# Mamba plus routed-expert kernel: expert weights fetched before token lists, per-block routing counts, reordered work around the conditional tail

A Trainium2 kernel in Tile, reviewed for correctness before it was run.

## The reference

~~~python
import numpy as np
import jax
import jax.numpy as jnp
def _softmax(x, axis=-1):
    return jax.nn.softmax(x, axis=axis)
def _gelu(x):
    return jax.nn.gelu(x, approximate=True)
def _silu(x):
    return jax.nn.silu(x)
def _sigmoid(x):
    return jax.nn.sigmoid(x)
def _layernorm(x, axis=-1, eps=1e-05):
    m = jnp.mean(x, axis=axis, keepdims=True)
    v = jnp.var(x, axis=axis, keepdims=True)
    return (x - m) / jnp.sqrt(v + eps)
def _scatter_add(tgt, idx, src, axis=0):
    return tgt.at[idx].add(src)
def _segment_sum(src, seg, n):
    return jax.ops.segment_sum(src, seg, n)
kernel_name = 'mk_seq_postln_d1_jaxref_r4_a0e41a'
def setup_inputs(seed: int=0):
    np.random.seed(seed)
    _w = jnp.asarray
    def _L0_attn_setup():
        import jax, jax.numpy as jnp
        import numpy as np
        D_MODEL, D_STATE, D_CONV, EXPAND = (256, 16, 4, 2)
        D_INNER = EXPAND * D_MODEL
        BATCH, SEQ = (2, 1024)
        key = jax.random.key(seed)
        ks = jax.random.split(key, 6)
        s = 0.02
        return {'input_tensor': jax.random.normal(ks[0], (BATCH, SEQ, D_MODEL), jnp.float32), 'W_in': jax.random.normal(ks[1], (D_MODEL, 2 * D_INNER), jnp.float32) * s, 'conv_w': jax.random.normal(ks[2], (D_INNER, 1, D_CONV), jnp.float32) * s, 'conv_b': jnp.zeros((D_INNER,), jnp.float32), 'W_x': jax.random.normal(ks[3], (D_INNER, 2 * D_STATE + 1), jnp.float32) * s, 'A_log': jnp.log(jnp.arange(1, D_STATE + 1, dtype=jnp.float32)), 'D_param': jnp.ones((D_INNER,), jnp.float32), 'W_out': jax.random.normal(ks[4], (D_INNER, D_MODEL), jnp.float32) * s}
    _L0_attn_in = _L0_attn_setup()
    def _L0_ffn_setup():
        import jax, jax.numpy as jnp
        import numpy as np
        D_MODEL, D_FF, N_EXP = (256, 1024, 8)
        key = jax.random.key(seed)
        ks = jax.random.split(key, 8)
        s = lambda fan_in: 1.0 / np.sqrt(fan_in)
        x = jax.random.normal(ks[0], (4, 512, D_MODEL), dtype=jnp.float32)
        Wr = jax.random.uniform(ks[1], (N_EXP, D_MODEL), jnp.float32, -s(D_MODEL), s(D_MODEL))
        br = jax.random.uniform(ks[2], (N_EXP,), jnp.float32, -s(D_MODEL), s(D_MODEL))
        W1 = jax.random.uniform(ks[3], (N_EXP, D_FF, D_MODEL), jnp.float32, -s(D_MODEL), s(D_MODEL))
        b1 = jax.random.uniform(ks[4], (N_EXP, D_FF), jnp.float32, -s(D_MODEL), s(D_MODEL))
        W2 = jax.random.uniform(ks[5], (N_EXP, D_MODEL, D_FF), jnp.float32, -s(D_FF), s(D_FF))
        b2 = jax.random.uniform(ks[6], (N_EXP, D_MODEL), jnp.float32, -s(D_FF), s(D_FF))
        return {'x': x, 'Wr': Wr, 'br': br, 'W1': W1, 'b1': b1, 'W2': W2, 'b2': b2}
    _L0_ffn_in = _L0_ffn_setup()
    _d = {'L0_attn_input_tensor': _L0_attn_in['input_tensor'], 'L0_attn_W_in': _L0_attn_in['W_in'], 'L0_attn_conv_w': _L0_attn_in['conv_w'], 'L0_attn_conv_b': _L0_attn_in['conv_b'], 'L0_attn_W_x': _L0_attn_in['W_x'], 'L0_attn_A_log': _L0_attn_in['A_log'], 'L0_attn_D_param': _L0_attn_in['D_param'], 'L0_attn_W_out': _L0_attn_in['W_out'], 'L0_ffn_Wr': _L0_ffn_in['Wr'], 'L0_ffn_br': _L0_ffn_in['br'], 'L0_ffn_W1': _L0_ffn_in['W1'], 'L0_ffn_b1': _L0_ffn_in['b1'], 'L0_ffn_W2': _L0_ffn_in['W2'], 'L0_ffn_b2': _L0_ffn_in['b2']}
    _x0 = _d['L0_attn_input_tensor']
    _d['L0_attn_input_tensor'] = jax.random.normal(jax.random.fold_in(jax.random.key(seed), 1), (1, 4096, 256), dtype=_x0.dtype)
    del _x0
    return _d
def reference(L0_attn_input_tensor, L0_attn_W_in, L0_attn_conv_w, L0_attn_conv_b, L0_attn_W_x, L0_attn_A_log, L0_attn_D_param, L0_attn_W_out, L0_ffn_Wr, L0_ffn_br, L0_ffn_W1, L0_ffn_b1, L0_ffn_W2, L0_ffn_b2):
    def _L0_attn_ref(input_tensor, W_in, conv_w, conv_b, W_x, A_log, D_param, W_out):
        import jax, jax.numpy as jnp
        import numpy as np
        D_MODEL, D_STATE, D_CONV, EXPAND = (256, 16, 4, 2)
        D_INNER = EXPAND * D_MODEL
        BATCH, SEQ = (2, 1024)
        b, seq, _ = input_tensor.shape
        n = D_STATE
        xz = input_tensor @ W_in
        conv_in, gated = (xz[..., :D_INNER], xz[..., D_INNER:])
        y = jax.lax.conv_general_dilated(conv_in.transpose(0, 2, 1), conv_w, window_strides=(1,), padding=[(D_CONV - 1, 0)], dimension_numbers=('NCH', 'OIH', 'NCH'), feature_group_count=D_INNER) + conv_b[None, :, None]
        convolved = jax.nn.silu(y.transpose(0, 2, 1))
        x_dbl = convolved @ W_x
        delta = jax.nn.softplus(x_dbl[..., :1])
        Bm = x_dbl[..., 1:1 + n]
        Cm = x_dbl[..., 1 + n:]
        A = -jnp.exp(A_log)
        deltaA = jnp.exp(delta * A)
        deltaBx = delta * Bm * convolved[..., :n]
        def step(h, inp):
            dA, dBx, c = inp
            h = dA * h + dBx
            return (h, jnp.sum(h * c, axis=-1))
        h0 = jnp.zeros((b, n), convolved.dtype)
        _, ys = jax.lax.scan(step, h0, (deltaA.transpose(1, 0, 2), deltaBx.transpose(1, 0, 2), Cm.transpose(1, 0, 2)))
        ssm_out = ys.T[:, :, None]
        skip_out = ssm_out + convolved * D_param
        gated_out = skip_out * jax.nn.silu(gated)
        return gated_out @ W_out
    def _L0_ffn_ref(x, Wr, br, W1, b1, W2, b2):
        import jax, jax.numpy as jnp
        import numpy as np
        D_MODEL, D_FF, N_EXP = (256, 1024, 8)
        B, S, D = x.shape
        xf = x.reshape(-1, D)
        logits = xf @ Wr.T + br
        expert_idx = jnp.argmax(logits, axis=-1)
        h = jax.nn.relu(jnp.einsum('td,efd->etf', xf, W1) + b1[:, None, :])
        y = jnp.einsum('etf,edf->etd', h, W2) + b2[:, None, :]
        out = y[expert_idx, jnp.arange(xf.shape[0])]
        return out.reshape(B, S, D)
    x = L0_attn_input_tensor
    x = _layernorm(x + _L0_attn_ref(x, L0_attn_W_in, L0_attn_conv_w, L0_attn_conv_b, L0_attn_W_x, L0_attn_A_log, L0_attn_D_param, L0_attn_W_out), axis=-1)
    x = _layernorm(x + _L0_ffn_ref(x, L0_ffn_Wr, L0_ffn_br, L0_ffn_W1, L0_ffn_b1, L0_ffn_W2, L0_ffn_b2), axis=-1)
    return x
_drawn_inputs = setup_inputs
def setup_inputs(seed=0):
    import zlib
    import numpy as np
    out = dict(_drawn_inputs(seed))
    spreads = {'L0_attn_conv_b': (0.0, 0.354), 'L0_attn_D_param': (1.0, 0.6)}
    factors = {'L0_attn_W_in': 3.15,
     'L0_attn_conv_w': 8.0,
     'L0_attn_W_x': 8.0,
     'L0_attn_A_log': 8.0,
     'L0_attn_W_out': 2.937,
     'L0_ffn_b1': 4.035,
     'L0_ffn_b2': 3.17}
    for name, (base, spread) in spreads.items():
        noise = np.random.default_rng([zlib.crc32(name.encode()), seed]).standard_normal(out[name].shape)
        drawn = base * np.exp(spread * noise) if base else spread * noise
        out[name] = jnp.asarray(drawn.astype(out[name].dtype))
    for name, factor in factors.items():
        out[name] = (out[name] * factor).astype(out[name].dtype)
    return out
~~~

## The kernel before

This version passed the check below.

~~~python
from contextlib import ExitStack
import concourse.bass as bass
import concourse.tile as tile
from concourse import mybir
from concourse._compat import with_exitstack
from concourse.masks import make_identity
F32 = mybir.dt.float32
I32 = mybir.dt.int32
BF16 = mybir.dt.bfloat16
F16 = mybir.dt.float16
AF = mybir.ActivationFunctionType
ALU = mybir.AluOpType
AX = mybir.AxisListType
PSUM = bass.MemoryType.PSUM
DRAM = bass.MemoryType.DRAM
P = 128
T, D = 4096, 256
DI, NS, KC = 512, 16, 4
NE, FF = 8, 1024
TB = 512
NB = T // TB
JT = TB // P
NT = T // P
DC = D // P
CC = DI // P
FC = FF // P
NSB = (T + NE * (P - 1)) // P
EARLY = {n: -(-(n * TB - NE * (P - 1)) // P) for n in (3, 5, 6)}
SURE = 37
AHEAD = 2
EPS = 1e-5
Q, H = 32, 64
OFF = 2 * NE * T
XW = 2 * NS + 1
O2 = DC * FF
OB = O2 + FC * D
OC = OB + FC
WROW = OC + D
RD, RB, RC = 0, 32, 64
NR = RC + NS
LOG_TERMS = 7
@with_exitstack
def mamba_moe(
    ctx: ExitStack,
    tc: tile.TileContext,
    x: bass.AP,
    xT: bass.AP,
    W_in: bass.AP,
    conv_w: bass.AP,
    conv_b: bass.AP,
    W_x: bass.AP,
    A_log: bass.AP,
    D_param: bass.AP,
    W_out: bass.AP,
    W_outT: bass.AP,
    WrT: bass.AP,
    br: bass.AP,
    experts: bass.AP,
    out: bass.AP,
):
    nc = tc.nc
    ctx.enter_context(tc.manual_schedule(engines={mybir.EngineType.PE}))
    const = ctx.enter_context(tc.tile_pool(name="const", bufs=1))
    dram = ctx.enter_context(tc.tile_pool(name="dram", bufs=1, space=DRAM))
    ps = ctx.enter_context(tc.tile_pool(name="ps", bufs=3, space=PSUM))
    a2 = ctx.enter_context(tc.tile_pool(name="a2", bufs=2))
    a3 = ctx.enter_context(tc.tile_pool(name="a3", bufs=3))
    def bank(tag, name, bufs=None):
        return ps.tile([P, 512], F32, tag=tag, name=name, bufs=bufs)
    x1d = dram.tile([T + 1, D], F32, name="x1d")
    st = {}
    def load(i):
        xTb = a2.tile([P, DC, TB], F32, tag="xTb", name=f"xTb{i}")
        at = slice(i * TB, (i + 1) * TB)
        if i == 0:
            nc.sync.dma_start(xTb[:, 0, :], xT[0:P, at])
            nc.scalar.dma_start(xTb[:, 1, :], xT[P : 2 * P, at])
        else:
            nc.sync.dma_start(xTb, xT[:, at].rearrange("(c p) t -> p c t", p=P))
        xb = a2.tile([P, JT, D + NE], F32, tag="xb", name=f"xb{i}")
        st[i] = {"xTb": xTb, "xb": xb}
    def load_rows(i):
        nc.sync.dma_start(
            st[i]["xb"][:, :, 0:D], x[i * TB : (i + 1) * TB, :].rearrange("(j p) d -> p j d", p=P)
        )
    load(0)
    win = const.tile([P, DC, 2 * DI], F32, name="win")
    for at in (slice(0, DI), slice(DI, 2 * DI)):
        nc.sync.dma_start(win[:, 0, at], W_in[0:P, at])
        nc.scalar.dma_start(win[:, 1, at], W_in[P : 2 * P, at])
        if at.start == 0:
            cw = const.tile([P, CC, KC], F32, name="cw")
            nc.scalar.dma_start(cw, conv_w.rearrange("(c p) k -> p c k", p=P))
            cb = const.tile([P, CC], F32, name="cb")
            nc.sync.dma_start(cb, conv_b)
    wx = const.tile([P, CC, H], F32, name="wx")
    nc.vector.memset(wx, 0.0)
    nc.scalar.dma_start(wx[:, :, 0:XW], W_x.rearrange("(c p) n -> p c n", p=P))
    al = const.tile([NS, 1], F32, name="al")
    nc.scalar.dma_start(al, A_log)
    dp = const.tile([P, CC], F32, name="dp")
    nc.scalar.dma_start(dp, D_param)
    wout = const.tile([P, CC, D + NE], F32, name="wout")
    nc.scalar.dma_start(wout[:, :, 0:D], W_out.rearrange("(c p) d -> p c d", p=P))
    wr = const.tile([P, DC, Q], F32, name="wr")
    nc.vector.memset(wr, 0.0)
    nc.scalar.dma_start(wr[:, :, 0:NE], WrT.rearrange("(c p) e -> p c e", p=P))
    brb = const.tile([P, NE], F32, name="brb")
    nc.scalar.dma_start(brb, br.to_broadcast([P, NE]))
    ident = const.tile([P, P], F32, name="ident")
    make_identity(nc, ident)
    ones = const.tile([P, P], F32, name="ones")
    nc.gpsimd.memset(ones, 1.0)
    nega = const.tile([NS, 1], F32, name="nega")
    nc.scalar.activation(nega, al, AF.Exp)
    nc.vector.tensor_scalar(nega, nega, -1.0, None, ALU.mult)
    def iota(shape, pattern, base, channel, name, dtype=F32):
        t = const.tile(shape, dtype, name=name)
        nc.gpsimd.iota(
            t, pattern=pattern, base=base, channel_multiplier=channel,
            allow_small_or_imprecise_dtypes=True,
        )
        return t
    back = iota([P, NE], [[-1, NE]], NE, 0, "back")
    region = iota([P, NE], [[T, NE]], 0, 0, "region")
    part = iota([P, 1], [[0, 1]], 0, 1, "part")
    LH = NE * T // P // P
    lrow = iota([P, LH * P], [[P, LH * P]], 0, 0, "lrow", BF16)
    lcol = iota([P, P], [[1, P]], 0, 0, "lcol", BF16)
    prow = iota([P, LH], [[P * P, LH]], 0, P, "prow")
    blockno = iota([P, NSB], [[P, NSB]], 0, 0, "blockno")
    blockoff = iota([P, NSB], [[P, NSB]], OFF, 0, "blockoff")
    code = const.tile([P, NT], F32, name="code")
    for base, at in ((1, 0), (-T // 2, NT // 2)):
        nc.gpsimd.iota(
            code[:, at : at + NT // 2], pattern=[[P, NT // 2]], base=base, channel_multiplier=1,
            allow_small_or_imprecise_dtypes=True,
        )
    lists = const.tile([P, LH * P], F32, name="lists")
    nc.gpsimd.memset(lists, 0.0)
    nc.scalar.dma_start(x1d[T : T + 1, :], lists[0:1, 0:D])
    oneb = const.tile([P, P], BF16, name="oneb")
    nc.vector.tensor_copy(oneb, ones)
    trib = const.tile([P, P], BF16, name="trib")
    nc.gpsimd.affine_select(
        trib, oneb, pattern=[[1, P]], compare_op=ALU.is_gt, fill=0.0, base=0,
        channel_multiplier=-1,
    )
    ones8 = const.tile([P, NE], F32, name="ones8")
    nc.gpsimd.memset(ones8, 1.0)
    earlier = const.tile([P, NT + 1, NE], BF16, name="earlier")
    nc.gpsimd.memset(earlier, 0.0)
    def layernorm(pool, rows, n, done, name):
        mv = pool.tile([P, n, 2], F32, tag="mv", name=f"mv{name}")
        for j in range(n):
            st = pool.tile([P, 6], F32, tag="st", name=f"st{name}_{j}")
            nc.vector.bn_stats(st, rows[:, j, :])
            nc.vector.bn_aggr(mv[:, j, :], st)
        sd = pool.tile([P, n], F32, tag="sd", name=f"sd{name}")
        nc.vector.tensor_scalar(sd, mv[:, :, 1], EPS, None, ALU.add)
        nc.scalar.activation(sd, sd, AF.Sqrt)
        nc.vector.reciprocal(sd, sd)
        for j in range(n):
            nc.vector.tensor_scalar(
                done[:, j, :], rows[:, j, :], mv[:, j, 0:1], sd[:, j : j + 1],
                ALU.subtract, ALU.mult,
            )
    index = {}
    taken = const.tile([P, NE], F32, name="taken")
    held = []
    nc.gpsimd.memset(taken, 0.0)
    r1 = ctx.enter_context(tc.tile_pool(name="r1", bufs=1))
    def table(b0, nb, columns, rows, early):
        def small(tag, shape, dtype=F32):
            return r1.tile([P, *shape], dtype, tag=tag, name=f"{tag}{b0}")
        def wide(a):
            return a.unsqueeze(1).to_broadcast([P, nb, NE])
        pn = bank("tr", f"pn{b0}", 2)
        nc.tensor.matmul(
            pn[:, 0:NE], lhsT=oneb, rhs=earlier[:, columns, :], start=True, stop=True
        )
        up = small("up", [NE], I32)
        nc.vector.tensor_scalar(
            up, pn[:, 0:NE], 0.0 if early else float(P - 1), None, ALU.add
        )
        nc.vector.tensor_scalar(up, up, -P, None, ALU.bitwise_and)
        whole = small("whole", [NE])
        nc.vector.tensor_tensor(whole, up, taken, ALU.subtract)
        ends = small("ends", [NE])
        nc.vector.tensor_tensor_scan(ends, ones8, whole, 0.0, ALU.mult, ALU.add)
        starts = small("starts", [NE])
        nc.vector.tensor_tensor(starts, ends, whole, ALU.subtract)
        if not early:
            total = const.tile([1, 1], I32, name="total")
            nc.vector.tensor_copy(total, ends[0:1, NE - 1 : NE])
            held.extend(
                nc.values_load_multi_w_load_instructions(
                    total, min_val=0, max_val=nb * P, bass_reorder=False
                )[1]
            )
        shift = small("shift", [NE])
        nc.vector.scalar_tensor_tensor(shift, region, -float(OFF), starts, ALU.add, ALU.subtract)
        nc.vector.tensor_tensor(shift, shift, taken, ALU.add)
        number = blockno[:, 0:nb].unsqueeze(2).to_broadcast([P, nb, NE])
        past = small("past", [nb, NE])
        nc.vector.tensor_tensor(past, wide(ends), number, ALU.is_le)
        here = small("here", [nb, NE])
        nc.vector.tensor_tensor(here, wide(starts), number, ALU.is_le)
        nc.vector.tensor_tensor(here, here, past, ALU.subtract)
        nc.vector.tensor_tensor(here, here, wide(shift), ALU.mult)
        row = small("row", [nb])
        nc.vector.tensor_reduce(row, here, AX.X, ALU.add)
        nc.vector.tensor_tensor(row, row, blockoff[:, 0:nb], ALU.add)
        pick = small("pick", [LH, nb])
        for h in range(LH):
            nc.vector.tensor_scalar(pick[:, h, :], row, prow[:, h : h + 1], None, ALU.is_equal)
        eb = small("eb", [nb])
        nc.vector.tensor_reduce(eb, past, AX.X, ALU.add)
        nc.vector.tensor_scalar(eb, eb, float(NE - 1), float(P), ALU.min, ALU.mult)
        widx = const.tile([P, nb], I32, name=f"widx{b0}")
        nc.vector.tensor_scalar(widx, eb, part, None, ALU.add)
        if early:
            left = small("left", [NE])
            nc.vector.tensor_scalar(left, starts, -1.0, float(nb * P), ALU.mult, ALU.add)
            nc.vector.scalar_tensor_tensor(left, left, 0.0, whole, ALU.max, ALU.min)
            nc.vector.tensor_tensor(taken, taken, left, ALU.add)
        def lookup():
            pi = bank("tr", f"pi{b0}", 2)
            for h in range(LH):
                nc.tensor.matmul(
                    pi[:, 0:nb], lhsT=lists[:, h * P : (h + 1) * P], rhs=pick[:, h, :],
                    start=(h == 0), stop=(h == LH - 1),
                )
            half = small("half", [nb])
            nc.vector.tensor_scalar(half, pi[:, 0:nb], 0.0, -float(T + 1), ALU.is_gt, ALU.mult)
            tidx = const.tile([P, nb], I32, name=f"tidx{b0}")
            nc.vector.scalar_tensor_tensor(tidx, pi[:, 0:nb], float(T), half, ALU.add, ALU.add)
            for b in range(nb):
                index[b0 + b] = rows, widx[:, b : b + 1], tidx[:, b : b + 1]
        return lookup
    m2 = ctx.enter_context(tc.tile_pool(name="m2", bufs=2))
    m3 = ctx.enter_context(tc.tile_pool(name="m3", bufs=3))
    woutT = m3.tile([P, DC, DI], F32, tag="we", name="woutT")
    nc.scalar.dma_start(woutT, W_outT.rearrange("(c p) n -> p c n", p=P))
    fold = const.tile([P, 2, NE], F32, name="fold")
    iq = ident.rearrange("p (g q) -> p g q", q=Q)
    nc.vector.tensor_tensor(fold, iq[:, 0:2, 0:NE], iq[:, 2:4, 0:NE], ALU.add)
    foldx = const.tile([P, XW], F32, name="foldx")
    nc.vector.tensor_tensor(foldx, ident[:, 0:XW], ident[:, H : H + XW], ALU.add)
    nsw = const.tile([P, NE], F32, name="nsw")
    def router_weights():
        pw = bank("tr", "pw", 2)
        for dc in range(DC):
            nc.tensor.matmul(
                pw[:, 0:NE], lhsT=ones, rhs=wr[:, dc, 0:NE], start=(dc == 0), stop=(dc == DC - 1)
            )
        nc.vector.tensor_scalar(nsw, pw[:, 0:NE], -1.0, None, ALU.mult)
        po = bank("tr", "pwo", 2)
        pov = po[:, 0 : CC * NE].rearrange("p (c e) -> p c e", e=NE)
        for c in range(CC):
            for dc in range(DC):
                nc.tensor.matmul(
                    pov[:, c, :], lhsT=woutT[:, dc, c * P : (c + 1) * P], rhs=wr[:, dc, 0:NE],
                    start=(dc == 0), stop=(dc == DC - 1),
                )
        nc.scalar.copy(wout[:, :, D : D + NE], pov)
    def fetch(b):
        xg = m3.tile([P, D], F32, tag="xg", name=f"xg{b}", bufs=4)
        nc.gpsimd.indirect_dma_start(
            out=xg, out_offset=None, in_=x1d[0 : index[b][0], :],
            in_offset=bass.IndirectOffsetOnAxis(ap=index[b][2], axis=0),
        )
        we = m3.tile([P, WROW], F32, tag="we", name=f"we{b}")
        nc.gpsimd.indirect_dma_start(
            out=we, out_offset=None, in_=experts,
            in_offset=bass.IndirectOffsetOnAxis(ap=index[b][1], axis=0),
        )
        return xg, we
    fetched, turned, hid, open_ = {}, {}, {}, {}
    current = 0
    def prefetch(b):
        for ahead in range(b, min(b + AHEAD, (SURE if b < SURE else NSB) - 1) + 1):
            if ahead in index and ahead not in fetched:
                fetched[ahead] = fetch(ahead)
    def turn(b):
        px = bank("tr", f"pg{b}", 2)
        for dc in range(DC):
            nc.tensor.transpose(
                px[:, dc * P : (dc + 1) * P], fetched[b][0][:, dc * P : (dc + 1) * P], ident
            )
        turned[b] = m2.tile([P, DC * P], F32, tag="xgT", name=f"xgT{b}")
        nc.vector.tensor_copy(turned[b], px[:, 0 : DC * P])
    def hidden(b, half):
        we, xgT = fetched[b][1], turned[b]
        if half == 0:
            hid[b] = m2.tile([P, FC, P], F32, tag="hT", name=f"hT{b}")
        hT = hid[b]
        ph = bank("mm", f"ph{b}_{half}")
        fcs = range(half * FC // 2, (half + 1) * FC // 2)
        for n, fc in enumerate(fcs):
            for dc in range(DC):
                at = dc * FF + fc * P
                nc.tensor.matmul(
                    ph[:, n * P : (n + 1) * P], lhsT=we[:, at : at + P],
                    rhs=xgT[:, dc * P : (dc + 1) * P],
                    start=(dc == 0), stop=(dc == DC - 1),
                )
        for n, fc in enumerate(fcs):
            bias = we[:, OB + fc : OB + fc + 1]
            if half == 0:
                nc.scalar.activation(hT[:, fc, :], ph[:, n * P : (n + 1) * P], AF.Relu, bias=bias)
            else:
                nc.vector.tensor_scalar(
                    hT[:, fc, :], ph[:, n * P : (n + 1) * P], bias, 0.0, ALU.add, ALU.max
                )
    def close(b, half):
        xg, we = fetched[b]
        hT = hid[b]
        if half == 0:
            open_[b] = bank("o", f"pe{b}")
        py = open_[b]
        for fc in range(half * FC // 2, (half + 1) * FC // 2):
            at = O2 + fc * D
            nc.tensor.matmul(
                py[:, 0:D], lhsT=hT[:, fc, :], rhs=we[:, at : at + D],
                start=(fc == 0), stop=(fc == FC - 1),
            )
        if half == 0:
            return
        xs = m2.tile([P, D], F32, tag="xs", name=f"xs{b}")
        nc.vector.tensor_tensor(xs, xg, we[:, OC : OC + D], ALU.add)
        r = m2.tile([P, 1, D], F32, tag="r", name=f"r{b}")
        nc.vector.tensor_tensor(r[:, 0, :], py[:, 0:D], xs, ALU.add)
        y = m3.tile([P, 1, D], F32, tag="y", name=f"y{b}")
        layernorm(m2, r, 1, y, f"m{b}")
        nc.gpsimd.indirect_dma_start(
            out=out, out_offset=bass.IndirectOffsetOnAxis(ap=index[b][2], axis=0),
            in_=y[:, 0, :], in_offset=None, bounds_check=T - 1, oob_is_err=False,
        )
    def blocks(*span):
        nonlocal current
        turn_next = True
        for b in range(*span):
            current = b
            prefetch(b)
            if turn_next:
                turn(b)
            hidden(b, 0)
            yield
            hidden(b, 1)
            yield
            turn_next = b + 1 not in fetched
            if not turn_next:
                turn(b + 1)
            close(b, 0)
            yield
            close(b, 1)
            yield
    quarters = blocks(0, SURE)
    def expert(n=1):
        for _ in range(n):
            next(quarters)
    def project(i, c):
        s = st[i]
        xTb = s["xTb"]
        if c == 0:
            s["xc"] = a2.tile([P, CC, KC - 1 + TB], F32, tag="xc", name=f"xc{i}")
            s["cv"] = a3.tile([P, CC, TB], F32, tag="cv", name=f"cv{i}")
            s["sg"] = a3.tile([P, CC, TB], F32, tag="sg", name=f"sg{i}")
            if i == 0:
                nc.gpsimd.memset(s["xc"][:, :, 0 : KC - 1], 0.0)
            else:
                nc.gpsimd.tensor_copy(
                    s["xc"][:, :, 0 : KC - 1], st[i - 1]["xc"][:, :, TB : TB + KC - 1]
                )
        xc, cv, sg = s["xc"], s["cv"], s["sg"]
        pm = bank("mm", f"pm{i}_{c}")
        for dc in range(DC):
            nc.tensor.matmul(
                pm, lhsT=win[:, dc, c * P : (c + 1) * P], rhs=xTb[:, dc, :],
                start=(dc == 0), stop=(dc == DC - 1),
            )
        if c >= CC:
            nc.scalar.activation(sg[:, c - CC, :], pm, AF.Silu)
            return
        nc.scalar.copy(xc[:, c, KC - 1 :], pm)
        acc = a3.tile([P, TB], F32, tag="acc", name=f"acc{i}_{c}")
        nc.scalar.activation(
            acc, pm, AF.Identity, scale=cw[:, c, KC - 1 : KC], bias=cb[:, c : c + 1]
        )
        for k in range(KC - 1):
            nc.vector.scalar_tensor_tensor(
                acc, xc[:, c, k : k + TB], cw[:, c, k : k + 1], acc, ALU.mult, ALU.add
            )
        nc.scalar.activation(cv[:, c, :], acc, AF.Silu)
    def gauge(i):
        s_, cv = st[i], st[i]["cv"]
        px = bank("tr", f"px{i}", 2)
        for c in range(CC):
            g = c % 2 * H
            nc.tensor.matmul(
                px[g : g + H, :], lhsT=wx[:, c, :], rhs=cv[:, c, :],
                start=(c < 2), stop=(c >= CC - 2), tile_position=(0, g),
            )
        s_["pxs"] = a2.tile([P, TB], F32, tag="pxs", name=f"pxs{i}", bufs=1)
        nc.scalar.copy(s_["pxs"], px)
    def gauge_out(i):
        s_ = st[i]
        px = bank("tr", f"pxo{i}", 2)
        pxv = px[:, 0 : JT * XW].rearrange("p (j n) -> p j n", n=XW)
        for j in range(JT):
            nc.tensor.matmul(
                pxv[:, j, :], lhsT=s_["pxs"][:, j * P : (j + 1) * P], rhs=foldx,
                start=True, stop=True,
            )
        sr = a2.tile([P, JT, NR], F32, tag="sr", name=f"sr{i}")
        nc.gpsimd.memset(sr, 0.0)
        xd = a2.tile([P, JT, 1 + NS], F32, tag="xd", name=f"xd{i}")
        nc.scalar.copy(xd, pxv[:, :, 0 : 1 + NS])
        nc.scalar.copy(sr[:, :, RC : RC + NS], pxv[:, :, 1 + NS : XW])
        x0 = xd[:, :, 0]
        e = a2.tile([P, JT], F32, tag="e", name=f"e{i}")
        nc.vector.scalar_tensor_tensor(e, x0, -1.0, x0, ALU.mult, ALU.min)
        nc.scalar.activation(e, e, AF.Exp)
        s = a2.tile([P, JT], F32, tag="s", name=f"s{i}")
        nc.vector.tensor_scalar(s, e, 2.0, None, ALU.add)
        nc.vector.reciprocal(s, s)
        nc.vector.tensor_tensor(s, s, e, ALU.mult)
        w = a2.tile([P, JT], F32, tag="w", name=f"w{i}")
        nc.vector.tensor_tensor(w, s, s, ALU.mult)
        q = a2.tile([P, JT], F32, tag="q", name=f"q{i}")
        nc.vector.tensor_scalar(q, w, 1.0 / (2 * LOG_TERMS + 1), None, ALU.mult)
        for k in range(LOG_TERMS - 1, 0, -1):
            nc.vector.scalar_tensor_tensor(q, q, 1.0 / (2 * k + 1), w, ALU.add, ALU.mult)
        nc.vector.scalar_tensor_tensor(q, q, 1.0, s, ALU.add, ALU.mult)
        delta = a2.tile([P, JT], F32, tag="delta", name=f"delta{i}")
        nc.vector.tensor_scalar(delta, x0, 0.0, None, ALU.max)
        nc.vector.scalar_tensor_tensor(delta, q, 2.0, delta, ALU.mult, ALU.add)
        dwide = delta.unsqueeze(2).to_broadcast([P, JT, NS])
        nc.vector.tensor_copy(sr[:, :, RD : RD + NS], dwide)
        nc.vector.tensor_tensor(sr[:, :, RB : RB + NS], xd[:, :, 1 : 1 + NS], dwide, ALU.mult)
        s_["sr"] = sr
    def scan(i):
        s_, cv, sr = st[i], st[i]["cv"], st[i]["sr"]
        hbefore = st[i - 1]["h"] if i else None
        pt = bank("tr", f"pt{i}", 2)
        for j in range(JT):
            nc.tensor.transpose(pt[0:NR, j * P : (j + 1) * P], sr[:, j, :], ident)
        dA = a2.tile([NS, TB], F32, tag="dA", name=f"dA{i}", bufs=1)
        nc.scalar.activation(dA, pt[RD : RD + NS, :], AF.Exp, scale=nega)
        dBx = a2.tile([NS, TB], F32, tag="dBx", name=f"dBx{i}", bufs=1)
        nc.vector.tensor_tensor(dBx, pt[RB : RB + NS, :], cv[0:NS, 0, :], ALU.mult)
        h = a2.tile([NS, TB], F32, tag="h", name=f"h{i}")
        nc.vector.tensor_tensor_scan(
            h, dA, dBx, 0.0 if hbefore is None else hbefore[:, TB - 1 : TB],
            ALU.mult, ALU.add,
        )
        hC = a2.tile([NS, TB], F32, tag="hC", name=f"hC{i}")
        nc.vector.tensor_tensor(hC, pt[RC : RC + NS, :], h, ALU.mult)
        s_["h"], s_["hC"] = h, hC
    def gate(i):
        cv, sg = st[i]["cv"], st[i]["sg"]
        py = bank("o", f"py{i}")
        nc.tensor.matmul(py, lhsT=ones[0:NS, :], rhs=st[i]["hC"], start=True, stop=True)
        for c in range(CC):
            nc.vector.scalar_tensor_tensor(
                cv[:, c, :], cv[:, c, :], dp[:, c : c + 1], py, ALU.mult, ALU.add
            )
            eng = nc.vector if c == CC - 1 or (c % 2 and i >= NB - 2) else nc.gpsimd
            eng.tensor_tensor(sg[:, c, :], cv[:, c, :], sg[:, c, :], ALU.mult)
    def look(i):
        prx = bank("tr", f"prx{i}", 2)
        n = TB // 2
        for dc in range(DC):
            for h in range(2):
                g = (2 * dc + h) * Q
                nc.tensor.matmul(
                    prx[g : g + Q, 0:n], lhsT=wr[:, dc, :],
                    rhs=st[i]["xTb"][:, dc, h * n : (h + 1) * n], start=True, stop=True,
                    tile_position=(0, g),
                )
        st[i]["rx"] = a2.tile([P, n], F32, tag="rx", name=f"rx{i}")
        nc.scalar.copy(st[i]["rx"], prx[:, 0:n])
    def look_out(i):
        pf = bank("tr", f"pf{i}", 2)
        pfv = pf[:, 0 : JT * NE].rearrange("p (h s e) -> p h s e", s=2, e=NE)
        for s in range(2):
            nc.tensor.matmul(
                pfv[:, :, s, :], lhsT=st[i]["rx"][:, s * P : (s + 1) * P], rhs=fold,
                start=True, stop=True,
            )
        nc.scalar.copy(
            st[i]["xb"][:, :, D : D + NE], pf[:, 0 : JT * NE].rearrange("p (j e) -> p j e", e=NE)
        )
    def project_out(i, j):
        s_, sg, xb = st[i], st[i]["sg"], st[i]["xb"]
        po = bank("o", f"po{i}_{j}")
        for c in range(CC):
            nc.tensor.matmul(
                po[:, 0 : D + NE], lhsT=sg[:, c, j * P : (j + 1) * P], rhs=wout[:, c, :],
                start=(c == 0), stop=(c == CC - 1),
            )
        nc.vector.tensor_tensor(xb[:, j, :], po[:, 0 : D + NE], xb[:, j, :], ALU.add)
        if j == 0:
            s_["mv"] = a2.tile([P, JT, 2], F32, tag="mva", name=f"mva{i}")
        sta = a2.tile([P, 6], F32, tag="sta", name=f"sta{i}_{j}")
        nc.vector.bn_stats(sta, xb[:, j, 0:D])
        nc.vector.bn_aggr(s_["mv"][:, j, :], sta)
        if j < JT - 1:
            return
        mv = s_["mv"]
        sd = s_["sd"] = a2.tile([P, JT], F32, tag="sda", name=f"sda{i}")
        nc.vector.tensor_scalar(sd, mv[:, :, 1], EPS, None, ALU.add)
        nc.scalar.activation(sd, sd, AF.Sqrt)
        nc.vector.reciprocal(sd, sd)
        nm = a2.tile([P, JT], F32, tag="nma", name=f"nma{i}")
        nc.vector.scalar_tensor_tensor(nm, mv[:, :, 0], -1.0, sd, ALU.mult, ALU.mult)
        x1 = a2.tile([P, JT, D], F32, tag="x1", name=f"x1{i}", bufs=1)
        for j in range(JT):
            nc.scalar.activation(
                x1[:, j, :], xb[:, j, 0:D], AF.Identity,
                scale=sd[:, j : j + 1], bias=nm[:, j : j + 1],
            )
        nc.sync.dma_start(
            x1d[i * TB : (i + 1) * TB, :].rearrange("(j p) d -> p j d", p=P), x1
        )
    def choose(i):
        mv, sd = st[i]["mv"], st[i]["sd"]
        def by_expert(a):
            return a.unsqueeze(2).to_broadcast([P, JT, NE])
        def by_token(a):
            return a.unsqueeze(1).to_broadcast([P, JT, NE])
        lg = a2.tile([P, JT, NE], F32, tag="lg", name=f"lg{i}")
        nc.vector.tensor_tensor(lg, by_token(nsw), by_expert(mv[:, :, 0]), ALU.mult)
        nc.vector.tensor_tensor(lg, lg, st[i]["xb"][:, :, D : D + NE], ALU.add)
        nc.vector.tensor_tensor(lg, lg, by_expert(sd), ALU.mult)
        nc.vector.tensor_tensor(lg, lg, by_token(brb), ALU.add)
        best = a2.tile([P, JT], F32, tag="best", name=f"best{i}")
        nc.vector.tensor_reduce(best, lg, AX.X, ALU.max)
        nc.vector.tensor_tensor(lg, lg, by_expert(best), ALU.is_equal)
        nc.vector.tensor_tensor(lg, lg, by_token(back), ALU.mult)
        nc.vector.tensor_reduce(best, lg, AX.X, ALU.max)
        oh = a2.tile([P, JT, NE], BF16, tag="oh", name=f"oh{i}")
        nc.vector.tensor_tensor(oh, by_token(back), by_expert(best), ALU.is_equal)
        for j in range(JT):
            at = i * JT + j
            nc.vector.tensor_tensor(
                earlier[:, at + 1, :], earlier[:, at, :], oh[:, j, :], ALU.add
            )
        st[i]["oh"], st[i]["best"] = oh, best
    def rank(i):
        oh, best = st[i]["oh"], st[i]["best"]
        pr = bank("tr", f"pr{i}", 2)
        prv = pr[:, 0 : JT * NE]
        nc.tensor.matmul(
            prv, lhsT=trib, rhs=oh.rearrange("p j e -> p (j e)"), start=True, stop=False
        )
        nc.tensor.matmul(
            prv, lhsT=oneb,
            rhs=earlier[:, i * JT : (i + 1) * JT, :].rearrange("p j e -> p (j e)"),
            start=False, stop=True,
        )
        rk = a2.tile([P, JT, NE], F32, tag="rk", name=f"rk{i}")
        nc.vector.tensor_tensor(
            rk, prv.rearrange("p (j e) -> p j e", e=NE),
            region.unsqueeze(1).to_broadcast([P, JT, NE]), ALU.add,
        )
        nc.vector.tensor_tensor(rk, rk, oh, ALU.mult)
        nc.vector.tensor_reduce(best, rk, AX.X, ALU.add)
        at = a2.tile([P, JT], I32, tag="at", name=f"at{i}")
        nc.vector.tensor_copy(at, best)
        coli = a2.tile([P, JT], I32, tag="coli", name=f"coli{i}")
        nc.vector.tensor_scalar(coli, at, P - 1, None, ALU.bitwise_and)
        row = a2.tile([P, JT], F32, tag="row", name=f"row{i}")
        nc.vector.tensor_tensor(row, best, coli, ALU.subtract)
        col = a2.tile([P, JT], F32, tag="col", name=f"col{i}")
        nc.vector.tensor_copy(col, coli)
        rowh = a2.tile([P, JT, LH * P], F16, tag="rowh", name=f"rowh{i}", bufs=1)
        colh = a2.tile([P, JT, P], F16, tag="colh", name=f"colh{i}", bufs=1)
        for j in range(JT):
            (nc.vector if i >= NB - 3 else nc.gpsimd).tensor_scalar(
                rowh[:, j, :], lrow, row[:, j : j + 1],
                code[:, i * JT + j : i * JT + j + 1], ALU.is_equal, ALU.mult,
            )
            nc.vector.tensor_scalar(
                colh[:, j, :], lcol, col[:, j : j + 1], None, ALU.is_equal
            )
        st[i]["rowh"], st[i]["colh"] = rowh, colh
    def place(i):
        rowh, colh = st[i]["rowh"], st[i]["colh"]
        pz = bank("tr", f"pz{i}", 2)
        for h in range(LH):
            for j in range(JT):
                nc.tensor.matmul(
                    pz[:, h * P : (h + 1) * P], lhsT=rowh[:, j, h * P : (h + 1) * P],
                    rhs=colh[:, j, :], start=(j == 0), stop=(j == JT - 1),
                )
        nc.vector.tensor_tensor(lists, lists, pz[:, 0 : LH * P], ALU.add)
    lookups = {}
    def blocks_of(i):
        done = len(index)
        if i + 1 in EARLY:
            lookups[i] = table(done, EARLY[i + 1] - done, (i + 1) * JT, (i + 1) * TB, True)
        elif i == NB - 1:
            lookups[i] = table(done, NSB - done, NT, T + 1, False)
    def tokens_of(i):
        if i in lookups:
            lookups[i]()
            prefetch(current)
    def have(i):
        return 0 <= i < NB
    load_rows(0)
    for k in range(NB):
        if have(k + 1):
            load(k + 1)
            load_rows(k + 1)
        a, b, c = k - 1, k - 2, k - 3
        fill = {NB - 2: (0, 0, 0, 1, 2, 2, 2), NB - 1: (1, 1, 1, 1, 2, 2, 1)}.get(k, (0,) * 7)
        project(k, 0)
        if have(b):
            gate(b)
        if have(c - 1):
            tokens_of(c - 1)
        expert(fill[0])
        project(k, 1)
        if have(a):
            gauge(a)
        if k == 0:
            router_weights()
        expert(fill[1])
        project(k, 2)
        expert(fill[2])
        project(k, 3)
        if have(a):
            gauge_out(a)
        if have(c):
            rank(c)
            blocks_of(c)
        if have(b):
            project_out(b, 0)
        expert(fill[3])
        project(k, 4)
        if have(a):
            look_out(a)
        if have(b):
            project_out(b, 1)
        expert(fill[4])
        project(k, 5)
        look(k)
        if have(a):
            scan(a)
        if have(b):
            project_out(b, 2)
        expert(fill[5])
        project(k, 6)
        if have(c):
            place(c)
        if have(b):
            project_out(b, 3)
            choose(b)
        expert(fill[6])
        project(k, 7)
    a, b, c = NB - 1, NB - 2, NB - 3
    gate(b)
    gauge(a)
    tokens_of(c - 1)
    expert(2)
    gauge_out(a)
    expert()
    rank(c)
    blocks_of(c)
    expert(2)
    project_out(b, 0)
    expert()
    look_out(a)
    project_out(b, 1)
    scan(a)
    expert()
    project_out(b, 2)
    expert()
    place(c)
    project_out(b, 3)
    choose(b)
    expert(2)
    tokens_of(c)
    gate(a)
    expert(3)
    rank(b)
    expert(2)
    project_out(a, 0)
    expert()
    project_out(a, 1)
    expert()
    project_out(a, 2)
    place(b)
    project_out(a, 3)
    choose(a)
    expert(4)
    rank(a)
    blocks_of(a)
    expert(5)
    place(a)
    expert(2)
    tokens_of(a)
    for _ in quarters:
        pass
    with tc.If(held[0] > (SURE - EARLY[6]) * P, preferred_fallthrough_block=False):
        for _ in blocks(SURE, NSB):
            pass
def kernel(**inputs):
    import concourse.bacc as bacc
    import numpy as np
    from concourse.bass_utils import run_bass_kernel_spmd
    def given(name):
        return np.asarray(inputs[name])
    x = given("L0_attn_input_tensor").reshape(T, D)
    w1 = given("L0_ffn_W1").reshape(NE, FF, DC, P).transpose(0, 3, 2, 1).reshape(NE * P, DC * FF)
    w2 = given("L0_ffn_W2").reshape(NE, D, FC, P).transpose(0, 3, 2, 1).reshape(NE * P, FC * D)
    b1 = given("L0_ffn_b1").reshape(NE, FC, P).transpose(0, 2, 1).reshape(NE * P, FC)
    b2 = np.broadcast_to(given("L0_ffn_b2")[:, None, :], (NE, P, D)).reshape(NE * P, D)
    arrays = {
        "x": x,
        "xT": x.T,
        "W_in": given("L0_attn_W_in"),
        "conv_w": given("L0_attn_conv_w").reshape(DI, KC),
        "conv_b": given("L0_attn_conv_b").reshape(CC, P).T,
        "W_x": given("L0_attn_W_x"),
        "A_log": given("L0_attn_A_log").reshape(NS, 1),
        "D_param": given("L0_attn_D_param").reshape(CC, P).T,
        "W_out": given("L0_attn_W_out"),
        "W_outT": given("L0_attn_W_out").T,
        "WrT": given("L0_ffn_Wr").T,
        "br": given("L0_ffn_br").reshape(1, NE),
        "experts": np.concatenate([w1, w2, b1, b2], axis=1),
    }
    arrays = {f"in_{k}": np.ascontiguousarray(v) for k, v in arrays.items()}
    nc = bacc.Bacc("TRN2", target_bir_lowering=False, num_devices=1)
    args = [
        nc.dram_tensor(k, v.shape, mybir.dt.from_np(v.dtype), kind="ExternalInput").ap()
        for k, v in arrays.items()
    ]
    args.append(nc.dram_tensor("out_0", (T, D), F32, kind="ExternalOutput").ap())
    with tile.TileContext(nc) as tc:
        mamba_moe(tc, *args)
    r = run_bass_kernel_spmd(nc, [arrays], core_ids=[0])
    return r.results[0]["out_0"].reshape(1, T, D)
~~~

## The change

The change gives the expert stage an earlier start. Within the `AHEAD` window of `prefetch`, a block's weights are fetched as soon as `table` knows the expert, and its token rows once `lookup` has run, so `fetched` is split into `xgs` and `wes`. Routing counts are kept per 512-token block, and the prefix inside a block is formed by extra PE matmuls in `rank`. The first W_in slice arrives sooner, `router_weights` moves to the second trip, the expert quarters are redistributed, and two certain blocks are held back to run after the conditional ones.

~~~diff
--- before.py
+++ after.py
@@ -84,9 +84,9 @@
             st[i]["xb"][:, :, 0:D], x[i * TB : (i + 1) * TB, :].rearrange("(j p) d -> p j d", p=P)
         )
     load(0)
     win = const.tile([P, DC, 2 * DI], F32, name="win")
-    for at in (slice(0, DI), slice(DI, 2 * DI)):
+    for at in (slice(0, P), slice(P, DI), slice(DI, 2 * DI)):
         nc.sync.dma_start(win[:, 0, at], W_in[0:P, at])
         nc.scalar.dma_start(win[:, 1, at], W_in[P : 2 * P, at])
         if at.start == 0:
             cw = const.tile([P, CC, KC], F32, name="cw")
@@ -147,9 +147,9 @@
         channel_multiplier=-1,
     )
     ones8 = const.tile([P, NE], F32, name="ones8")
     nc.gpsimd.memset(ones8, 1.0)
-    earlier = const.tile([P, NT + 1, NE], BF16, name="earlier")
+    earlier = const.tile([P, NB + 1, NE], BF16, name="earlier")
     nc.gpsimd.memset(earlier, 0.0)
     def layernorm(pool, rows, n, done, name):
         mv = pool.tile([P, n, 2], F32, tag="mv", name=f"mv{name}")
         for j in range(n):
@@ -164,9 +164,9 @@
             nc.vector.tensor_scalar(
                 done[:, j, :], rows[:, j, :], mv[:, j, 0:1], sd[:, j : j + 1],
                 ALU.subtract, ALU.mult,
             )
-    index = {}
+    index, weights = {}, {}
     taken = const.tile([P, NE], F32, name="taken")
     held = []
     nc.gpsimd.memset(taken, 0.0)
     r1 = ctx.enter_context(tc.tile_pool(name="r1", bufs=1))
@@ -218,8 +218,10 @@
         nc.vector.tensor_reduce(eb, past, AX.X, ALU.add)
         nc.vector.tensor_scalar(eb, eb, float(NE - 1), float(P), ALU.min, ALU.mult)
         widx = const.tile([P, nb], I32, name=f"widx{b0}")
         nc.vector.tensor_scalar(widx, eb, part, None, ALU.add)
+        for b in range(nb):
+            weights[b0 + b] = widx[:, b : b + 1]
         if early:
             left = small("left", [NE])
             nc.vector.tensor_scalar(left, starts, -1.0, float(nb * P), ALU.mult, ALU.add)
             nc.vector.scalar_tensor_tensor(left, left, 0.0, whole, ALU.max, ALU.min)
@@ -235,9 +237,9 @@
             nc.vector.tensor_scalar(half, pi[:, 0:nb], 0.0, -float(T + 1), ALU.is_gt, ALU.mult)
             tidx = const.tile([P, nb], I32, name=f"tidx{b0}")
             nc.vector.scalar_tensor_tensor(tidx, pi[:, 0:nb], float(T), half, ALU.add, ALU.add)
             for b in range(nb):
-                index[b0 + b] = rows, widx[:, b : b + 1], tidx[:, b : b + 1]
+                index[b0 + b] = rows, tidx[:, b : b + 1]
         return lookup
     m2 = ctx.enter_context(tc.tile_pool(name="m2", bufs=2))
     m3 = ctx.enter_context(tc.tile_pool(name="m3", bufs=3))
     woutT = m3.tile([P, DC, DI], F32, tag="we", name="woutT")
@@ -263,36 +265,34 @@
                     pov[:, c, :], lhsT=woutT[:, dc, c * P : (c + 1) * P], rhs=wr[:, dc, 0:NE],
                     start=(dc == 0), stop=(dc == DC - 1),
                 )
         nc.scalar.copy(wout[:, :, D : D + NE], pov)
-    def fetch(b):
-        xg = m3.tile([P, D], F32, tag="xg", name=f"xg{b}", bufs=4)
-        nc.gpsimd.indirect_dma_start(
-            out=xg, out_offset=None, in_=x1d[0 : index[b][0], :],
-            in_offset=bass.IndirectOffsetOnAxis(ap=index[b][2], axis=0),
-        )
-        we = m3.tile([P, WROW], F32, tag="we", name=f"we{b}")
-        nc.gpsimd.indirect_dma_start(
-            out=we, out_offset=None, in_=experts,
-            in_offset=bass.IndirectOffsetOnAxis(ap=index[b][1], axis=0),
-        )
-        return xg, we
-    fetched, turned, hid, open_ = {}, {}, {}, {}
+    xgs, wes, turned, hid, open_ = {}, {}, {}, {}, {}
     current = 0
     def prefetch(b):
-        for ahead in range(b, min(b + AHEAD, (SURE if b < SURE else NSB) - 1) + 1):
-            if ahead in index and ahead not in fetched:
-                fetched[ahead] = fetch(ahead)
+        for n in range(b, min(b + AHEAD, (SURE if b < SURE else NSB) - 1) + 1):
+            if n in index and n not in xgs:
+                xgs[n] = m3.tile([P, D], F32, tag="xg", name=f"xg{n}", bufs=4)
+                nc.gpsimd.indirect_dma_start(
+                    out=xgs[n], out_offset=None, in_=x1d[0 : index[n][0], :],
+                    in_offset=bass.IndirectOffsetOnAxis(ap=index[n][1], axis=0),
+                )
+            if n in weights and n not in wes:
+                wes[n] = m3.tile([P, WROW], F32, tag="we", name=f"we{n}")
+                nc.gpsimd.indirect_dma_start(
+                    out=wes[n], out_offset=None, in_=experts,
+                    in_offset=bass.IndirectOffsetOnAxis(ap=weights[n], axis=0),
+                )
     def turn(b):
         px = bank("tr", f"pg{b}", 2)
         for dc in range(DC):
             nc.tensor.transpose(
-                px[:, dc * P : (dc + 1) * P], fetched[b][0][:, dc * P : (dc + 1) * P], ident
+                px[:, dc * P : (dc + 1) * P], xgs[b][:, dc * P : (dc + 1) * P], ident
             )
         turned[b] = m2.tile([P, DC * P], F32, tag="xgT", name=f"xgT{b}")
         nc.vector.tensor_copy(turned[b], px[:, 0 : DC * P])
     def hidden(b, half):
-        we, xgT = fetched[b][1], turned[b]
+        we, xgT = wes[b], turned[b]
         if half == 0:
             hid[b] = m2.tile([P, FC, P], F32, tag="hT", name=f"hT{b}")
         hT = hid[b]
         ph = bank("mm", f"ph{b}_{half}")
@@ -313,9 +313,9 @@
                 nc.vector.tensor_scalar(
                     hT[:, fc, :], ph[:, n * P : (n + 1) * P], bias, 0.0, ALU.add, ALU.max
                 )
     def close(b, half):
-        xg, we = fetched[b]
+        xg, we = xgs[b], wes[b]
         hT = hid[b]
         if half == 0:
             open_[b] = bank("o", f"pe{b}")
         py = open_[b]
@@ -333,31 +333,29 @@
         nc.vector.tensor_tensor(r[:, 0, :], py[:, 0:D], xs, ALU.add)
         y = m3.tile([P, 1, D], F32, tag="y", name=f"y{b}")
         layernorm(m2, r, 1, y, f"m{b}")
         nc.gpsimd.indirect_dma_start(
-            out=out, out_offset=bass.IndirectOffsetOnAxis(ap=index[b][2], axis=0),
+            out=out, out_offset=bass.IndirectOffsetOnAxis(ap=index[b][1], axis=0),
             in_=y[:, 0, :], in_offset=None, bounds_check=T - 1, oob_is_err=False,
         )
     def blocks(*span):
         nonlocal current
-        turn_next = True
         for b in range(*span):
             current = b
             prefetch(b)
-            if turn_next:
+            if b not in turned:
                 turn(b)
             hidden(b, 0)
             yield
             hidden(b, 1)
             yield
-            turn_next = b + 1 not in fetched
-            if not turn_next:
+            if b + 1 in xgs:
                 turn(b + 1)
             close(b, 0)
             yield
             close(b, 1)
             yield
-    quarters = blocks(0, SURE)
+    quarters = blocks(0, SURE - 2)
     def expert(n=1):
         for _ in range(n):
             next(quarters)
     def project(i, c):
@@ -541,25 +539,27 @@
         nc.vector.tensor_tensor(lg, lg, by_token(back), ALU.mult)
         nc.vector.tensor_reduce(best, lg, AX.X, ALU.max)
         oh = a2.tile([P, JT, NE], BF16, tag="oh", name=f"oh{i}")
         nc.vector.tensor_tensor(oh, by_token(back), by_expert(best), ALU.is_equal)
-        for j in range(JT):
-            at = i * JT + j
-            nc.vector.tensor_tensor(
-                earlier[:, at + 1, :], earlier[:, at, :], oh[:, j, :], ALU.add
-            )
+        here = a2.tile([P, NE], F32, tag="here", name=f"here{i}")
+        nc.vector.tensor_reduce(here, oh.rearrange("p j e -> p e j"), AX.X, ALU.add)
+        nc.vector.tensor_tensor(earlier[:, i + 1, :], earlier[:, i, :], here, ALU.add)
         st[i]["oh"], st[i]["best"] = oh, best
     def rank(i):
         oh, best = st[i]["oh"], st[i]["best"]
         pr = bank("tr", f"pr{i}", 2)
         prv = pr[:, 0 : JT * NE]
         nc.tensor.matmul(
             prv, lhsT=trib, rhs=oh.rearrange("p j e -> p (j e)"), start=True, stop=False
         )
+        ohr = oh.rearrange("p j e -> p (j e)")
+        for n in range(JT - 1, 0, -1):
+            nc.tensor.matmul(
+                prv[:, n * NE :], lhsT=oneb, rhs=ohr[:, 0 : (JT - n) * NE], start=False, stop=False
+            )
         nc.tensor.matmul(
-            prv, lhsT=oneb,
-            rhs=earlier[:, i * JT : (i + 1) * JT, :].rearrange("p j e -> p (j e)"),
-            start=False, stop=True,
+            prv.rearrange("p (j e) -> p j e", e=NE), lhsT=oneb,
+            rhs=earlier[:, i, :].unsqueeze(1).to_broadcast([P, JT, NE]), start=False, stop=True,
         )
         rk = a2.tile([P, JT, NE], F32, tag="rk", name=f"rk{i}")
         nc.vector.tensor_tensor(
             rk, prv.rearrange("p (j e) -> p j e", e=NE),
@@ -597,13 +597,14 @@
                 )
         nc.vector.tensor_tensor(lists, lists, pz[:, 0 : LH * P], ALU.add)
     lookups = {}
     def blocks_of(i):
-        done = len(index)
+        done = len(weights)
         if i + 1 in EARLY:
-            lookups[i] = table(done, EARLY[i + 1] - done, (i + 1) * JT, (i + 1) * TB, True)
+            lookups[i] = table(done, EARLY[i + 1] - done, i + 1, (i + 1) * TB, True)
         elif i == NB - 1:
-            lookups[i] = table(done, NSB - done, NT, T + 1, False)
+            lookups[i] = table(done, NSB - done, NB, T + 1, False)
+        prefetch(current)
     def tokens_of(i):
         if i in lookups:
             lookups[i]()
             prefetch(current)
@@ -614,19 +615,17 @@
         if have(k + 1):
             load(k + 1)
             load_rows(k + 1)
         a, b, c = k - 1, k - 2, k - 3
-        fill = {NB - 2: (0, 0, 0, 1, 2, 2, 2), NB - 1: (1, 1, 1, 1, 2, 2, 1)}.get(k, (0,) * 7)
+        fill = {NB - 2: (0, 1, 1, 1, 1, 2, 2), NB - 1: (1, 1, 1, 2, 1, 2, 2)}.get(k, (0,) * 7)
         project(k, 0)
         if have(b):
             gate(b)
-        if have(c - 1):
-            tokens_of(c - 1)
         expert(fill[0])
         project(k, 1)
         if have(a):
             gauge(a)
-        if k == 0:
+        if k == 1:
             router_weights()
         expert(fill[1])
         project(k, 2)
         expert(fill[2])
@@ -646,25 +645,26 @@
             project_out(b, 1)
         expert(fill[4])
         project(k, 5)
         look(k)
+        if have(b):
+            project_out(b, 2)
+        if have(c):
+            place(c)
+        expert(fill[5])
+        project(k, 6)
         if have(a):
             scan(a)
-        if have(b):
-            project_out(b, 2)
-        expert(fill[5])
-        project(k, 6)
-        if have(c):
-            place(c)
         if have(b):
             project_out(b, 3)
             choose(b)
         expert(fill[6])
         project(k, 7)
+        if have(c):
+            tokens_of(c)
     a, b, c = NB - 1, NB - 2, NB - 3
     gate(b)
     gauge(a)
-    tokens_of(c - 1)
     expert(2)
     gauge_out(a)
     expert()
     rank(c)
@@ -706,8 +706,10 @@
         pass
     with tc.If(held[0] > (SURE - EARLY[6]) * P, preferred_fallthrough_block=False):
         for _ in blocks(SURE, NSB):
             pass
+    for _ in blocks(SURE - 2, SURE):
+        pass
 def kernel(**inputs):
     import concourse.bacc as bacc
     import numpy as np
     from concourse.bass_utils import run_bass_kernel_spmd
~~~

## The check

The check is the build for the chip, then a run in the instruction-level simulator with its race detector on. The run must end, and the outputs must be finite and agree with the reference within bounds. The ways it can end:

A. it passes
B. a data race: two accesses to the same memory (SBUF, PSUM or DRAM) that nothing orders, a PSUM bank conflict among them
C. a semaphore race: a wait that different increments can meet, or an increment or clear that is not ordered with a wait and can change what the wait sees
D. deadlock or hang: instructions wait on each other for ever, whether the build finds the cycle, the simulator stops, or the run times out
E. NaN or inf turns up in an output or on the way
F. wrong values: finite, but they differ from the reference by more than the check allows
G. a read of memory that was never written or still holds another tile's data, or an access out of bounds
H. the build refuses the kernel: no space, an operand or instruction that the hardware rules do not allow, or a check of the builder such as low-precision accumulation
I. the chip stops the program with an error

## The review, before the run

Constants: NSB = 39, SURE = 37, EARLY = {3: 5, 5: 13, 6: 17}. The four tables therefore cover blocks 0–4, 5–12, 13–16 and 17–38.

**Least trusted: the held-back blocks after the If.**
- `quarters` now ends at block 34. The If traces `blocks(37, 39)`, and `blocks(35, 37)` is traced after it.
- Inside the If, `prefetch(37)` puts 37 and 38 into the Python dict `xgs`. This happens at trace time, whichever way the branch goes at run time.
- After the If, at b = 36, `if b + 1 in xgs:` is true for 37, so `turn(37)` is emitted a second time, unconditionally.
- Its two transposes read `xgs[37]`. The only write to that tile is the indirect DMA inside `tc.If(held[0] > (SURE - EARLY[6]) * P …)`.
- The old code ran 0–36 before the If, with prefetch capped at `SURE - 1`, so 37 was not yet in `fetched` at b = 36.

Whether the branch is taken decides the effect. The total is Σ ceil(count_e / 128) over 8 experts. With 4096 tokens and roughly uniform remainders it is usually 35–37, and 38 or more about 2% of the time. The branch is thus very probably skipped.

When it is skipped, xg37's slot (tag "xg", bufs=4) holds rows of an older block, such as xg33. The copy `turned[37]` is never consumed, so values would not suffer. The read itself is of bytes still owned by an earlier tile, which the simulator's ownership check may refuse. It passes only if that ownership check misses the access or the branch is taken.

**Slots across the If.**
- xg: 35, 36, 37 and 38 fill exactly 4.
- we: 35 and 36 stay live, and 37 takes the third slot. we38 can reuse we37's slot after `close(37, 1)`, inside the If. A free pool allows this; strict rotation would not.
- xgT: xgT35 is held across. xgT38 follows xgT37, which is free after `hidden(37, 1)`. Safe on the same terms.

**Quarter counts.** Trip 6 consumes 8 and trip 7 consumes 10.
- Quarter 17 starts block 4, whose tokens came from `tokens_of(2)` at the end of trip 5.
- `tokens_of(4)` at the end of trip 7 precedes quarter 19, so xg5 exists before block 5.
- `tokens_of(5)` runs after quarter 28 (block 6), and `tokens_of(7)` after quarter 46 (block 11). No missing key.

**Table state.** `done = len(weights)` gives 0, 5, 13, 17. `pick` (r1, bufs=1) is rewritten only after the previous lookup in each case. `tokens_of(c)` still follows `place(c)`, so `lists` is complete for its table. x1d rows were written one trip earlier.

**Rank arithmetic.** For sub-tile j, the shifted matmuls n = 1..j add the column totals of sub-tiles j−n. `earlier[:, i, :]` broadcast adds all previous blocks. This equals the old per-tile prefix. `start=True` covers all 32 columns, the later ones accumulate, and the last covers all with `stop=True`. Only one group uses that bank, which meets the written-bit rule in the Trainium skill's "PSUM — Partial Sum Buffer" page.

**Numerics and dtypes.** `here` is F32, so the reduction does not accumulate in BF16. `earlier` holds at most 32 per partition and `oh` is 0/1, all exact in BF16. 3-D matmul outputs were already used in `look_out`. The zero-step moving operand is new but an ordinary pattern.

**Ordering on PE.** `scan(a)` after `place(c)` is still before the next `gate(a)`. `router_weights` at k = 1 precedes the first `project_out` at k = 2, and woutT releases its "we" slot long before we2 at k = 5.

**Loads.** The three `win` slices cover 0–1024 without overlap. `cw` and `cb` are still created once.

**Space.** PSUM stays at 3 + 3 + 2 = 8 banks. `earlier` shrinks and `here` is tiny. Repeated names such as `row0` already existed in the passing version.

Chances: A 17%, B 3%, C 2%, D 7%, E 2%, F 3%, G 59%, H 6%, I 1%.

Forecast: G.

## The result

The version deadlocked.

~~~text
DeadlockException: Deadlock detected!
Tile we37_4606 (needed by I-4601, BassTileConditionalBlock from kernel.py::707) is waiting for a slot of tag 'we' of pool 'm3' (bufs=3); only 2 of that tag's slots are held (by we35_4473, we36_4539), but this control-flow block can't start until as many are free as its body uses.
If the tiles on a line above must be live at the same time, raise bufs= for their tag or give some of them another tag.
  line 745, in kernel: with tile.TileContext(nc) as tc:
~~~

## The repair

A later version passed the same check. Against the failing version:

~~~diff
--- before.py
+++ after.py
@@ -269,7 +269,7 @@
     xgs, wes, turned, hid, open_ = {}, {}, {}, {}, {}
     current = 0
     def prefetch(b):
-        for n in range(b, min(b + AHEAD, (SURE if b < SURE else NSB) - 1) + 1):
+        for n in range(b, min(b + AHEAD, SURE - 1) + 1) if b < SURE else (b,):
             if n in index and n not in xgs:
                 xgs[n] = m3.tile([P, D], F32, tag="xg", name=f"xg{n}", bufs=4)
                 nc.gpsimd.indirect_dma_start(
@@ -277,9 +277,9 @@
                     in_offset=bass.IndirectOffsetOnAxis(ap=index[n][1], axis=0),
                 )
             if n in weights and n not in wes:
-                wes[n] = m3.tile([P, WROW], F32, tag="we", name=f"we{n}")
+                wes[n] = wes.get(SURE) or m3.tile([P, WROW], F32, tag="we", name=f"we{n}")
                 nc.gpsimd.indirect_dma_start(
-                    out=wes[n], out_offset=None, in_=experts,
+                    out=wes[n][:, :], out_offset=None, in_=experts,
                     in_offset=bass.IndirectOffsetOnAxis(ap=weights[n], axis=0),
                 )
     def turn(b):
@@ -288,7 +288,7 @@
             nc.tensor.transpose(
                 px[:, dc * P : (dc + 1) * P], xgs[b][:, dc * P : (dc + 1) * P], ident
             )
-        turned[b] = m2.tile([P, DC * P], F32, tag="xgT", name=f"xgT{b}")
+        turned[b] = turned.get(SURE) or m2.tile([P, DC * P], F32, tag="xgT", name=f"xgT{b}")
         nc.vector.tensor_copy(turned[b], px[:, 0 : DC * P])
     def hidden(b, half):
         we, xgT = wes[b], turned[b]
~~~

## Which parts matter

Each of these was run through the same check:

- only the part of the repair at lines 272 to 272 (from `for n in range(b, min(b + AHEAD, (SURE if b < SURE else NSB) - 1) + 1)`) of the failing version: deadlocked, as before
- only the part of the repair at lines 280 to 282 (from `wes[n] = m3.tile([P, WROW], F32, tag="we", name=f"we{n}")`) of the failing version: deadlocked ("DeadlockException: Deadlock detected! / Tile xgT37_4620 (needed by I-4601, BassTileConditionalBlock from kernel.py::707) is waiting for a slot of tag 'xgT' of pool 'm2' (bufs=2); only 1 of that tag's slots is held (by xgT35_4573), but this control-flow block can't start until as many are free as its body uses. / If the tiles on a line above must be live at the same time, raise bufs= for their tag or give some of them another tag.")
- only the part of the repair at lines 291 to 291 (from `turned[b] = m2.tile([P, DC * P], F32, tag="xgT", name=f"xgT{b}")`) of the failing version: deadlocked, as before
- the repair without its part at lines 272 to 272 (from `for n in range(b, min(b + AHEAD, (SURE if b < SURE else NSB) - 1) + 1)`) of the failing version: passed the check
- the repair without its part at lines 280 to 282 (from `wes[n] = m3.tile([P, WROW], F32, tag="we", name=f"we{n}")`) of the failing version: deadlocked, as before
- the repair without its part at lines 291 to 291 (from `turned[b] = m2.tile([P, DC * P], F32, tag="xgT", name=f"xgT{b}")`) of the failing version: deadlocked ("DeadlockException: Deadlock detected! / Tile xgT37_4613 (needed by I-4601, BassTileConditionalBlock from kernel.py::707) is waiting for a slot of tag 'xgT' of pool 'm2' (bufs=2); only 1 of that tag's slots is held (by xgT35_4573), but this control-flow block can't start until as many are free as its body uses. / If the tiles on a line above must be live at the same time, raise bufs= for their tag or give some of them another tag.")

## Why

**The fault.** Two certain blocks were moved behind the conditional, and their tiles stay in their slots across it. The lines are `quarters = blocks(0, SURE - 2)`, the unchanged `for _ in blocks(SURE, NSB):` inside `tc.If`, and the new `for _ in blocks(SURE - 2, SURE):` after it. SURE is 37 and NSB is 39.

**Holders, written before the If.**
- At b = 33, `prefetch` reaches min(33 + 2, 36) = 35. At b = 34 it reaches 36. So we35 and we36 are written.
- At b = 34, `if b + 1 in xgs:` is true and `turn(35)` writes xgT35.
- The last readers of all three tiles are in `blocks(SURE - 2, SURE)`, which stands after the If in the code.

**Waiter, the If itself.** At b = 37, `prefetch` reaches min(39, 38) = 38, so the body makes we37 and we38. It also turns blocks 37 and 38, which makes xgT37 and xgT38.
- Tag "we" has bufs=3. Two slots are held, one is free, and the body uses two.
- Tag "xgT" has bufs=2. One slot is held, one is free, and the body uses two.
- Tag "xg" has bufs=4. Two are held, two are free, and the body uses two, so it fits.

The message states the rule: "this control-flow block can't start until as many are free as its body uses". The If waits for a slot that we35 or we36 holds. Those are released only by instructions that come later in the code than the If, and these cannot go ahead of it: `hidden(35, 0)` first writes hT35, and tiles of tag "hT" are first written in code order, after hT37 and hT38 of the body. The tool reports "we" first; "xgT" has the same shortage behind it.

The previous version ran blocks 0 to 36 before the If, so we35, we36 and xgT35 were not held across it.

**The repair.**
- Lines 280 to 282, `wes.get(SURE) or m3.tile(...)`, make block 38 use we37's tile. The body then uses one "we" slot. Applied alone, the run still deadlocked, now on xgT37 with xgT35 as the holder.
- Line 291, `turned.get(SURE) or m2.tile(...)`, does the same for "xgT". Applied alone, it deadlocked as before on "we".
- The repair without line 272 passed, so 280–282 and 291 together are enough. Leaving out either one deadlocked.

These lines cure the shortage: with both, the body uses one slot of "we" and one of "xgT". Line 291 also makes turned[36], written after the If, share that tile.

**Line 272** does not remove the deadlock. It makes `prefetch` inside the If fetch only its own block. Applied alone, block 38's fetch follows `close(37, 1)` in code order, yet the run deadlocked as before. So the body's two "we" tiles, though used one after the other, still counted separately.

Line 272 does matter to the shared tile. Without it, `prefetch(37)` loads block 38's weights over block 37's before `hidden(37, 0)` reads them. That harms nothing if the branch is skipped, or if both blocks belong to the same expert. At run time both are likely to be expert 7, since it is last in the table and `eb` is clamped to NE − 1.

**Not involved:** the per-block `earlier` counts, the extra matmuls in `rank`, the three `win` slices, and the moved `router_weights`, `scan` and `tokens_of`. The repair touches none of them.

**Not settled.** No run shows whether the branch is taken, or whether `[:, :]` on the DMA destination was needed apart from the rest of its part. Raising `bufs`, as the message suggests, is not run. A "we" slot is 4360 fp32 values, 17,440 bytes per partition, and the room left is not shown.

## On a chip

No program reaches a chip: the exception is raised while the build leaves `with tile.TileContext(nc) as tc:`. This rests on the tool message; what a chip would do with some other slot assignment is not shown.

## The review in hindsight

The review looked in the right place, named the held-back blocks as least trusted, and counted the holders correctly: "35 and 36 stay live, and 37 takes the third slot."

The step that went wrong is the next one: "we38 can reuse we37's slot after `close(37, 1)`, inside the If. A free pool allows this". It assumed that a slot recycled within the conditional body lowers the number of slots the block must find free before it starts. The same assumption cleared xgT with "Safe on the same terms."

The exact rule came with the message, but the code gave a warning before any run. `prefetch(37)` makes both we37 and we38 before any use of either, and an If is scheduled as one unit. Body use plus tiles held across was 2 + 2 against bufs=3, and 2 + 1 against bufs=2. Adding those sums for all three tags would have pointed to D, which got 7%.

The forecast rested on the second `turn(37)` after the If. That emission is real, but the repair leaves `if b + 1 in xgs:` unchanged and still passed. The check therefore did not refuse that read in the repaired version; no run shows whether the branch was taken there.

## What to carry to other kernels

When work is moved to after a conditional block, list the tiles written before it and read after it. For each tag among them, add the tiles the body makes and compare the sum with bufs. Count each of the body's tiles of such a tag separately: the run with only line 272 shows that using the "we" tiles one after the other did not help. A tag with nothing held across is another case: the body makes four "mm" tiles against bufs=3 in the versions that passed. When one tile is then shared to save a slot, check that the second load is issued after the last read of the first.
